# A change to a kernel

A Trainium2 kernel in Tile for eight cores. Each change is traced through the code before it is run; then its result is given, and at the end why.

## The inputs

From the reference program:

~~~python
kernel_name = 'mk_audio_tower_d1_tok_audfeat1024_r4_880198'
~~~

The reference program's inputs, by name, type and shape, before any split over the cores:

~~~text
x: bfloat16 [8, 750, 256]
L0_tok_conv_w: bfloat16 [256, 256, 2]
L0_tok_conv_b: bfloat16 [256]
L0_tok_ln_gamma: bfloat16 [256]
L0_tok_ln_beta: bfloat16 [256]
L0_attn_W_qkv: bfloat16 [256, 3072]
L0_attn_W_out: bfloat16 [1024, 256]
L0_ffn_router_w: bfloat16 [256, 8]
L0_ffn_router_b: bfloat16 [8]
L0_ffn_w1: bfloat16 [8, 256, 2048]
L0_ffn_b1: bfloat16 [8, 2048]
L0_ffn_w2: bfloat16 [8, 1024, 256]
L0_ffn_b2: bfloat16 [8, 256]
~~~

## The kernel

This version passes the check below.

~~~python
from contextlib import ExitStack
import concourse.bass as bass
from concourse import mybir
from concourse.libnrt import PhysicalAddress, get_dma_mask_from_physical, logical_to_physical_core_id
BF = mybir.dt.bfloat16
F32 = mybir.dt.float32
F16 = mybir.dt.float16
I32 = mybir.dt.int32
ALU = mybir.AluOpType
ACT = mybir.ActivationFunctionType
EngineType = mybir.EngineType
AX = mybir.AxisListType
P = 125
NT = 3
T = 375
NE = 8
CAP = 128
EPS = 1e-5
OFF = [0, 500, 375]
def input_shard_spec():
    return {"x": (("core_a", "core_b", "hbm"), None, None)}
def kernel(tc, ins, outs):
    nc = tc.nc
    out = outs[0]
    x = ins["x"]
    with (
        tc.sbuf_pool(name="const", bufs=1) as cp,
        tc.sbuf_pool(name="work", bufs=2) as wp,
        tc.psum_pool(name="psm", bufs=4) as pm,
    ):
        es = ExitStack()
        pb = es.enter_context(tc.psum_pool(name="psb", bufs=2))
        ap_ = es.enter_context(tc.sbuf_pool(name="early", bufs=1))
        def mm_tile(shape, dtype=F32):
            return pm.tile(shape, dtype, name="mm", tag="mm")
        onesf = cp.tile([128, 128], BF, name="onesf")
        nc.vector.memset(onesf[:], 1.0)
        ident = cp.tile([128, 128], BF, name="ident")
        nc.gpsimd.affine_select(
            out=ident[:], in_=onesf[:], pattern=[[-1, 128]], compare_op=ALU.is_equal, fill=0.0, base=0,
            channel_multiplier=1,
        )
        half = cp.tile([128, 128], BF, name="half")
        nc.vector.tensor_scalar(out=half[:], in0=ident[:], scalar1=0.5, scalar2=None, op0=ALU.mult)
        neghalf = cp.tile([128, 1], F32, name="neghalf")
        nc.vector.memset(neghalf[:], -0.5)
        wsrc = cp.tile([128, 512], BF, name="wsrc")
        nc.vector.memset(wsrc[:], 0.0)
        def keep_warm(n, cols=512):
            for _ in range(n):
                w = pm.tile([128, 512], F32, name="mm", tag="mm")
                nc.tensor.matmul(w[:, 0:cols], lhsT=wsrc[:, 0:128], rhs=wsrc[:, 0:cols], start=True, stop=True)
        xv = x[0, :, :].flatten().rearrange("(c p f) -> p c f", c=NT, p=P)
        x_sb = ap_.tile([P, NT, 512], BF, name="x_sb")
        cw_sb = ap_.tile([128, 2, 512], BF, name="cw_sb")
        rows = cp.tile([1, 784], BF, name="rows")
        nc.sync.dma_start(out=x_sb[:, 0, :], in_=xv[:, 0, :])
        nc.scalar.dma_start(
            out=cw_sb[:],
            in_=ins["L0_tok_conv_w"][:, :, :].flatten().rearrange("(c p f) -> p c f", c=2, p=128),
        )
        nc.sync.dma_start(out=x_sb[:, 1:3, :], in_=xv[:, 1:3, :])
        nc.gpsimd.dma_start(out=rows[0:1, 520:776], in_=ins["L0_tok_conv_b"][None, :])
        nc.gpsimd.dma_start(out=rows[0:1, 0:256], in_=ins["L0_tok_ln_gamma"][None, :])
        nc.gpsimd.dma_start(out=rows[0:1, 256:512], in_=ins["L0_tok_ln_beta"][None, :])
        wqkv = ap_.tile([128, 2, 3072], BF, name="wqkv")
        wqv = ins["L0_attn_W_qkv"].rearrange("(k p) f -> p k f", p=128)
        for s3 in (0, 1, 2):
            nc.sync.dma_start(out=wqkv[:, :, s3 * 1024:(s3 + 1) * 1024], in_=wqv[:, :, s3 * 1024:(s3 + 1) * 1024])
        nc.gpsimd.dma_start(out=rows[0:1, 512:520], in_=ins["L0_ffn_router_b"][None, :])
        wout = cp.tile([128, 8, 256], BF, name="wout")
        nc.sync.dma_start(out=wout[:], in_=ins["L0_attn_W_out"].rearrange("(k p) f -> p k f", p=128))
        rw = cp.tile([128, 2, 8], BF, name="rw")
        nc.sync.dma_start(out=rw[:], in_=ins["L0_ffn_router_w"].rearrange("(k p) f -> p k f", p=128))
        b1s = cp.tile([8, 2048], BF, name="b1s")
        nc.sync.dma_start(out=b1s[:], in_=ins["L0_ffn_b1"][:, :])
        b2s = cp.tile([8, 256], BF, name="b2s")
        nc.sync.dma_start(out=b2s[:], in_=ins["L0_ffn_b2"][:, :])
        w1 = cp.tile([128, NE, 2, 2048], BF, name="w1")
        w2 = cp.tile([128, NE, 8, 256], BF, name="w2")
        for e in range(NE):
            nc.sync.dma_start(
                out=w1[:, e, :, :], in_=ins["L0_ffn_w1"][e, :, :].rearrange("(k p) f -> p k f", p=128)
            )
            nc.sync.dma_start(
                out=w2[:, e, :, :], in_=ins["L0_ffn_w2"][e, :, :].rearrange("(k p) f -> p k f", p=128)
            )
        ut = cp.tile([128, 128], BF, name="ut")
        nc.gpsimd.affine_select(
            out=ut[:], in_=onesf[:], pattern=[[1, 128]], compare_op=ALU.is_gt, fill=0.0, base=0,
            channel_multiplier=-1,
        )
        iota = cp.tile([128, NE * CAP], F16, name="iota")
        nc.gpsimd.iota(iota[:], pattern=[[1, NE * CAP]], base=0, channel_multiplier=0,
                       allow_small_or_imprecise_dtypes=True)
        iem8 = cp.tile([128, NE], F32, name="iem8")
        nc.gpsimd.iota(iem8[:], pattern=[[1, NE]], base=-8, channel_multiplier=0,
                       allow_small_or_imprecise_dtypes=True)
        eoff = cp.tile([1, NE], BF, name="eoff")
        nc.gpsimd.iota(eoff[:], pattern=[[CAP, NE]], base=0, channel_multiplier=0,
                       allow_small_or_imprecise_dtypes=True)
        cwt = ap_.tile([128, 2, 2, 256], BF, name="cwt")
        xt = ap_.tile([128, NT, 4, P], BF, name="xt")
        def x_transpose(c):
            tp = mm_tile([128, 4, 128], BF)
            for q in range(4):
                nc.tensor.transpose(tp[:, q, 0:P], x_sb[:, c, q * 128:(q + 1) * 128], ident[0:P, 0:P])
            nc.vector.tensor_copy(xt[:, c, :, :], tp[:, :, 0:P])
        cbig = pb.tile([P, 2, 512], F32, name="cbig", tag="big")
        cbig2 = pb.tile([P, 2, 512], F32, name="cbig", tag="big")
        cps = [cbig[:, 0, 0:256], cbig[:, 1, 0:256], cbig2[:, 0, 0:256]]
        def conv(c):
            ps = cps[c]
            for k in range(2):
                for ih in range(2):
                    q = k * 2 + ih
                    nc.tensor.matmul(ps[:, ih * 128:(ih + 1) * 128], lhsT=xt[:, c, q, :], rhs=half[:],
                                     start=False, stop=False, skip_group_check=True)
                    nc.tensor.matmul(ps, lhsT=xt[:, c, q, :], rhs=cwt[:, k, ih, :], start=False, stop=(q == 3),
                                     skip_group_check=(q != 3))
        with tc.manual_schedule(engines={EngineType.PE}):
            keep_warm(9)
            x_transpose(0)
            cwv = cw_sb[:].rearrange("p c (i k) -> p c k i", k=2)
            for k in range(2):
                tp = mm_tile([128, 2, 256], BF)
                for ih in range(2):
                    for oc in range(2):
                        nc.tensor.transpose(
                            tp[:, ih, oc * 128:(oc + 1) * 128], cwv[:, oc, k, ih * 128:(ih + 1) * 128], ident[:]
                        )
                nc.scalar.copy(cwt[:, k, :, :], tp[:])
            for c in range(NT):
                nc.tensor.matmul(cps[c], lhsT=onesf[0:1, 0:P], rhs=rows[0:1, 520:776], start=True, stop=False)
            for c in range(NT):
                if c + 1 < NT:
                    x_transpose(c + 1)
                conv(c)
        gb = cp.tile([128, 512], F32, name="gb")
        g_ps = mm_tile([128, 512])
        nc.tensor.matmul(g_ps[:], lhsT=onesf[0:1, :], rhs=rows[0:1, 0:512], start=True, stop=True)
        nc.scalar.copy(gb[:], g_ps[:])
        def layernorm_stats(src):
            st = wp.tile([P, nc.vector.BN_STATS_DIM], F32, name="st", bufs=3)
            nc.vector.bn_stats(out=st[:], in_=src)
            mv = wp.tile([P, nc.vector.BN_AGGR_DIM], F32, name="mv", bufs=4)
            nc.vector.bn_aggr(out=mv[:], in_=st[:])
            ve = wp.tile([P, 1], F32, name="ve", bufs=3)
            nc.vector.tensor_scalar(out=ve[:], in0=mv[:, 1:2], scalar1=EPS, scalar2=None, op0=ALU.add)
            rstd = wp.tile([P, 1], F32, name="rstd", bufs=4)
            nc.gpsimd.tensor_tensor(out=rstd[:], in0=ve[:], in1=neghalf[0:P, :], op=ALU.pow)
            return mv, rstd
        h = cp.tile([P, NT, 256], F32, name="h")
        n1 = ap_.tile([P, NT, 256], BF, name="n1")
        nT = ap_.tile([128, 2, T], BF, name="nT")
        stats2 = []
        for c in range(NT):
            mv, rstd = layernorm_stats(cps[c])
            t1 = wp.tile([P, 256], F32, name="t1", bufs=3)
            nc.vector.scalar_tensor_tensor(out=t1[:], in0=cps[c], scalar=mv[:, 0:1], in1=gb[0:P, 0:256],
                                           op0=ALU.subtract, op1=ALU.mult)
            nc.vector.scalar_tensor_tensor(out=h[:, c, :], in0=t1[:], scalar=rstd[:],
                                           in1=gb[0:P, 256:512], op0=ALU.mult, op1=ALU.add)
            stats2.append(layernorm_stats(h[:, c, :]))
        hhi = ap_.tile([P, NT, 256], BF, name="hhi")
        hlo = ap_.tile([P, NT, 256], BF, name="hlo")
        for c in range(NT):
            nc.gpsimd.tensor_copy(hhi[:, c, :], h[:, c, :])
            nc.gpsimd.tensor_tensor(out=hlo[:, c, :], in0=h[:, c, :], in1=hhi[:, c, :], op=ALU.subtract)
        def normalise(dst, dstT, src, st, c):
            nc.vector.tensor_scalar(out=dst[:, c, :], in0=src, scalar1=st[0][:, 0:1], scalar2=st[1][:],
                                    op0=ALU.subtract, op1=ALU.mult)
            tp = mm_tile([128, 2, 128], BF)
            for k in range(2):
                nc.tensor.transpose(tp[:, k, 0:P], dst[:, c, k * 128:(k + 1) * 128], ident[0:P, 0:P])
            nc.scalar.copy(dstT[:, :, c * P:(c + 1) * P], tp[:, :, 0:P])
        for c in range(NT):
            normalise(n1, nT, h[:, c, :], stats2[c], c)
        vaug = cp.tile([P, NT, 16, 65], BF, name="vaug")
        nc.gpsimd.memset(vaug[:, :, :, 64:65], 1.0)
        qk = cp.tile([128, 2, 8, T], BF, name="qk")
        def qk_proj(hp):
            for s in range(2):
                ps = mm_tile([128, T])
                for k in range(2):
                    col = s * 1024 + hp * 128
                    nc.tensor.matmul(ps[:], lhsT=wqkv[:, k, col:col + 128], rhs=nT[:, k, :], start=(k == 0),
                                     stop=(k == 1))
                (nc.scalar.copy if s == 0 else nc.vector.tensor_copy)(qk[:, s, hp, :], ps[:])
        def v_proj(c, half_):
            ps = mm_tile([P, 512])
            for k in range(2):
                col = 2048 + half_ * 512
                nc.tensor.matmul(ps[:], lhsT=nT[:, k, c * P:(c + 1) * P], rhs=wqkv[:, k, col:col + 512],
                                 start=(k == 0), stop=(k == 1))
            (nc.scalar.copy if c == 0 else nc.vector.tensor_copy)(
                vaug[:, c, half_ * 8:(half_ + 1) * 8, 0:64], ps[:].rearrange("p (h d) -> p h d", d=64))
        O = ap_.tile([P, NT, 1024], BF, name="O")
        OT = cp.tile([128, 8, T], BF, name="OT")
        rall = cp.tile([P, 8, 2, 3, 1], F32, name="rall")
        pts = {}
        def scores(hp):
            pt = wp.tile([P, 2, 750], BF, name="pt", bufs=3)
            pts[hp] = pt
            sc1 = pb.tile([P, 2, 512], F32, name="sc", tag="big")
            sc2 = pb.tile([P, 2, 512], F32, name="sc", tag="big")
            for j, dst in ((0, sc1[:, :, 0:375]), (2, sc1[:, :, 375:500]), (1, sc2[:, :, 0:250])):
                lo = j * P
                for hh in range(2):
                    b = hh * 64
                    nc.tensor.matmul(dst[:, hh, :], lhsT=qk[b:b + 64, 1, hp, lo:lo + P],
                                     rhs=qk[b:b + 64, 0, hp, lo:T], start=True, stop=True)
            nc.scalar.activation(out=pt[:, :, 0:500], in_=sc1[:, :, 0:500], func=ACT.Exp, scale=0.125)
            blk = pt[:].rearrange("p h (b f) -> p h b f", b=2)[:, :, :, 0:P]
            nc.gpsimd.affine_select(out=blk, in_=blk, pattern=[[0, 2], [0, 2], [1, P]], compare_op=ALU.is_ge,
                                    fill=0.0, base=0, channel_multiplier=-1)
            nc.scalar.activation(out=pt[:, :, 500:750], in_=sc2[:, :, 0:250], func=ACT.Exp, scale=0.125)
            blk = pt[:, :, 500:500 + P]
            nc.gpsimd.affine_select(out=blk, in_=blk, pattern=[[0, 2], [1, P]], compare_op=ALU.is_ge, fill=0.0,
                                    base=0, channel_multiplier=-1)
        def attend(hp):
            pt = pts.pop(hp)
            av = mm_tile([P, 2, 3, 65])
            for hh in range(2):
                for i in range(3):
                    for j in range(i + 1):
                        o = OFF[j] + (i - j) * P
                        nc.tensor.matmul(av[:, hh, i, :], lhsT=pt[:, hh, o:o + P], rhs=vaug[:, j, hp * 2 + hh, :],
                                         start=(j == 0), stop=(j == i))
            r = rall[:, hp, :, :, :]
            nc.vector.reciprocal(r, av[:, :, :, 64:65])
            nc.vector.tensor_tensor(
                out=O[:, :, hp * 128:(hp + 1) * 128].rearrange("p i (h d) -> p h i d", h=2),
                in0=av[:, :, :, 0:64], in1=r.to_broadcast([P, 2, 3, 64]), op=ALU.mult,
            )
        def o_transpose(hp, src):
            tp = mm_tile([128, 3, 128], BF)
            for i in range(3):
                nc.tensor.transpose(tp[:, i, 0:P], src[:, i, hp * 128:(hp + 1) * 128], ident[0:P, 0:P])
            nc.vector.tensor_copy(OT[:, hp, :].rearrange("p (i t) -> p i t", i=3), tp[:, :, 0:P])
        h2 = cp.tile([P, NT, 256], F32, name="h2")
        n2 = cp.tile([P, NT, 256], BF, name="n2")
        n2T = cp.tile([128, 2, T], BF, name="n2T")
        b1T = cp.tile([128, 16, NE], F32, name="b1T")
        wps = []
        def b1_transpose():
            tp = mm_tile([128, 16, 16], BF)
            for m in range(16):
                nc.tensor.transpose(tp[:, m, 0:8], b1s[:, m * 128:(m + 1) * 128], ident[0:8, 0:8])
            nc.vector.tensor_copy(b1T[:], tp[:, :, 0:8])
        def out_proj(hps_, first, last):
            for c in range(NT):
                if first:
                    nc.tensor.matmul(wps[c], lhsT=ident[0:P, 0:P], rhs=hhi[:, c, :], start=True, stop=False)
                    nc.tensor.matmul(wps[c], lhsT=ident[0:P, 0:P], rhs=hlo[:, c, :], start=False, stop=False)
                for hp in hps_:
                    nc.tensor.matmul(wps[c], lhsT=OT[:, hp, c * P:(c + 1) * P], rhs=wout[:, hp, :], start=False,
                                     stop=(last and hp == hps_[-1]))
        with tc.manual_schedule(engines={EngineType.PE}):
            qk_proj(0)
            scores(0)
            qk_proj(1)
            for c in range(NT):
                v_proj(c, 0)
            for hp in range(8):
                if hp < 7:
                    scores(hp + 1)
                if hp == 6:
                    scr = cp.tile([1, 1], F32, name="scr")
                    nc.scalar.activation(out=scr[:], in_=pts[7][0:1, 0, 740:741], func=ACT.Sigmoid)
                if hp < 6:
                    qk_proj(hp + 2)
                if hp < 3:
                    v_proj(hp, 1)
                if hp:
                    o_transpose(hp - 1, O)
                if hp == 7:
                    wob = pb.tile([P, 2, 512], F32, name="wob", tag="big")
                    wob2 = pb.tile([P, 2, 512], F32, name="wob", tag="big")
                    wps += [wob[:, 0, 0:256], wob[:, 1, 0:256], wob2[:, 0, 0:256]]
                    b1_transpose()
                    out_proj(range(6), True, False)
                attend(hp)
            o_transpose(7, O)
            out_proj(range(6, 8), False, True)
            keep_warm(8)
            st3 = []
            for c in range(NT):
                st3.append(layernorm_stats(wps[c]))
                nc.scalar.copy(h2[:, c, :], wps[c])
            lg = mm_tile([P, NT, NE])
            for c in range(NT):
                normalise(n2, n2T, wps[c], st3[c], c)
                keep_warm(1)
            for c in range(NT):
                nc.tensor.matmul(lg[:, c, :], lhsT=onesf[0:1, 0:P], rhs=rows[0:1, 512:520], start=True, stop=False)
                for k in range(2):
                    nc.tensor.matmul(lg[:, c, :], lhsT=n2T[:, k, c * P:(c + 1) * P], rhs=rw[:, k, :], start=False,
                                     stop=(k == 1))
            keep_warm(4)
        okm = cp.tile([P, 48], F32, name="okm")
        rflat = rall[:].rearrange("p a b c d -> p (a b c d)")
        nc.gpsimd.tensor_scalar(out=okm[:], in0=rflat, scalar1=1e-25, scalar2=None, op0=ALU.is_ge)
        okm2 = cp.tile([P, 48], F32, name="okm2")
        nc.gpsimd.tensor_scalar(out=okm2[:], in0=rflat, scalar1=1e25, scalar2=None, op0=ALU.is_le)
        nc.gpsimd.tensor_tensor(out=okm[:], in0=okm[:], in1=okm2[:], op=ALU.mult)
        bad = cp.tile([P, 1], F32, name="bad")
        nc.vector.tensor_reduce(out=bad[:], in_=okm[:], axis=AX.X, op=ALU.min)
        badb = cp.tile([P, 1], BF, name="badb")
        nc.gpsimd.tensor_scalar(out=badb[:], in0=bad[:], scalar1=-512.0, scalar2=512.0, op0=ALU.mult, op1=ALU.add)
        es.close()
        lp_ = es.enter_context(tc.sbuf_pool(name="late", bufs=1, reuse_waits="tile"))
        pl = es.enter_context(tc.psum_pool(name="psl", bufs=1, reuse_waits="tile"))
        oh = cp.tile([P, NT, NE], BF, name="oh")
        i8 = iem8[0:P, None, :].to_broadcast([P, NT, NE])
        def top1(lg):
            mx = wp.tile([P, NT, 1], F32, name="mx")
            nc.vector.tensor_reduce(out=mx[:], in_=lg[:], axis=AX.X, op=ALU.max)
            ge = wp.tile([P, NT, NE], F32, name="ge")
            nc.vector.tensor_tensor(out=ge[:], in0=lg[:], in1=mx[:].to_broadcast([P, NT, NE]), op=ALU.is_ge)
            nc.vector.tensor_tensor(out=ge[:], in0=ge[:], in1=i8, op=ALU.mult)
            idx = wp.tile([P, NT, 1], F32, name="idx")
            nc.vector.tensor_reduce(out=idx[:], in_=ge[:], axis=AX.X, op=ALU.min)
            nc.vector.tensor_tensor(out=oh[:], in0=i8, in1=idx[:].to_broadcast([P, NT, NE]), op=ALU.is_equal)
        top1(lg)
        cum = mm_tile([P, NT, NE])
        with tc.manual_schedule(engines={EngineType.PE}):
            for c in range(NT):
                nc.tensor.matmul(cum[:, c, :], lhsT=onesf[0:1, 0:P], rhs=eoff[:], start=True, stop=False)
                for c2 in range(c + 1):
                    nc.tensor.matmul(cum[:, c, :], lhsT=(ut if c2 == c else onesf)[0:P, 0:P], rhs=oh[:, c2, :],
                                     start=False, stop=(c2 == c))
        rk = cp.tile([P, NT, NE], F32, name="rk")
        nc.vector.tensor_tensor(out=rk[:], in0=cum[:], in1=oh[:], op=ALU.mult)
        slot = cp.tile([P, NT, 1], F32, name="slot")
        nc.vector.tensor_reduce(out=slot[:], in_=rk[:], axis=AX.X, op=ALU.add)
        cnt = mm_tile([1, NE])
        for c in range(NT):
            nc.tensor.matmul(cnt[:], lhsT=onesf[0:P, 0:1], rhs=oh[:, c, :], start=(c == 0), stop=False)
        nc.tensor.matmul(cnt[:], lhsT=onesf[0:P, 0:1], rhs=badb[:].to_broadcast([P, NE]), start=False, stop=True)
        cnt_i = lp_.tile([1, NE], I32, name="cnt_i")
        nc.vector.tensor_scalar(out=cnt_i[:], in0=cnt[:], scalar1=1.0, scalar2=float(CAP), op0=ALU.max, op1=ALU.min)
        regs = [nc.tensor.alloc_register(name=f"cnt{e}") for e in range(NE)]
        one_r = nc.tensor.alloc_register(name="one")
        nc.tensor.reg_mov(one_r, 1)
        sreg = [nc.tensor.shape_register(e) for e in range(NE)]
        eng = nc.scalar
        rr = [eng.alloc_register(name=f"acnt{e}") for e in range(NE)]
        one = eng.alloc_register(name="aone")
        eng.reg_mov(one, 1)
        asr = [eng.shape_register(e) for e in range(NE)]
        for g in range(2):
            gs = slice(g * 4, g * 4 + 4)
            nc.tensor.load(regs[gs], cnt_i[0:1, gs])
            nc.tensor.move_shape(sreg[gs], [[(one_r, r), (one_r, one_r), (one_r, one_r), (one_r, one_r)]
                                            for r in regs[gs]])
            eng.load(rr[gs], cnt_i[0:1, gs])
            eng.move_shape(asr[gs], [[(one, r), (one, one), (one, one), (one, one)] for r in rr[gs]])
        perm = lp_.tile([P, NT, NE * CAP], BF, name="perm")
        xg = lp_.tile([128, 2, NE * CAP], BF, name="xg")
        for hf in range(2):
            cs = slice(hf * 512, (hf + 1) * 512)
            for c in range(NT):
                nc.vector.tensor_scalar(out=perm[:, c, cs], in0=iota[0:P, cs], scalar1=slot[:, c, :], scalar2=None,
                                        op0=ALU.is_equal)
        def gather(hf):
            cs = slice(hf * 512, (hf + 1) * 512)
            for k in range(2):
                ps = mm_tile([128, 512])
                for c in range(NT):
                    nc.tensor.matmul(ps[:], lhsT=n2[:, c, k * 128:(k + 1) * 128], rhs=perm[:, c, cs], start=(c == 0),
                                     stop=(c == NT - 1))
                (nc.vector.tensor_copy if (hf, k) == (1, 1) else nc.scalar.copy)(xg[:, k, cs], ps[:])
        permT = lp_.tile([128, NE, T], BF, name="permT")
        ohT = lp_.tile([8, NT, P], BF, name="ohT")
        def perm_transpose(c):
            tp = mm_tile([128, NE, 128], BF)
            for e in range(NE):
                nc.tensor.transpose(tp[:, e, 0:P], perm[:, c, e * CAP:(e + 1) * CAP], ident[0:P, 0:P])
            (nc.scalar.copy if c == 1 else nc.vector.tensor_copy)(permT[:, :, c * P:(c + 1) * P], tp[:, :, 0:P])
        def oh_transpose():
            tp = mm_tile([8, NT, 128], BF)
            for c in range(NT):
                nc.tensor.transpose(tp[:, c, 0:P], oh[:, c, :], ident[0:P, 0:P])
            nc.vector.tensor_copy(ohT[:], tp[:, :, 0:P])
        ths = [lp_.tile([128, 4, CAP], F32, name=f"th{i}") for i in range(2)]
        for t_ in ths:
            nc.gpsimd.memset(t_[:], 0.0)
        Y = lp_.tile([128, NE, 256], BF, name="Y")
        every = lp_.tile([P, NT, 8, 256], BF, name="every")
        fin = lp_.tile([P, NT, 256], BF, name="fin")
        hgs = [pl.tile([128, 4, CAP], F32, name=f"hg{i}") for i in range(2)]
        has = [pl.tile([128, 4, CAP], F32, name=f"ha{i}") for i in range(2)]
        for t_ in has:
            nc.scalar.memzero(t_[:])
        zs = {}
        def up(e, hf):
            if hf == 0:
                zs[e] = wp.tile([128, 8, CAP], BF, name="z")
            z, hg, ha, th = zs[e], hgs[hf], has[hf], ths[hf]
            rhs = [xg[:, k, e * CAP:(e + 1) * CAP].shape_from_register(sreg[e]) for k in range(2)]
            for ag, hps in ((1, hg), (0, ha)):
                for m in range(4):
                    col = ag * 1024 + (hf * 4 + m) * 128
                    dst = hps[:, m, :].shape_from_register(sreg[e])
                    for k in range(2):
                        nc.tensor.matmul(dst, lhsT=w1[:, e, k, col:col + 128], rhs=rhs[k], start=(k == 0),
                                         stop=(k == 1))
            for m in range(4):
                q = hf * 4 + m
                nc.scalar.activation(out=th[:, m, :].shape_from_register(asr[e]),
                                     in_=hg[:, m, :].shape_from_register(asr[e]), func=ACT.Sigmoid,
                                     bias=b1T[:, 8 + q, e:e + 1])
                nc.vector.scalar_tensor_tensor(out=z[:, q, :], in0=ha[:, m, :], scalar=b1T[:, q, e:e + 1],
                                               in1=th[:, m, :], op0=ALU.add, op1=ALU.mult)
        def down(e):
            yps = mm_tile([128, 256])
            z = zs.pop(e)
            for m in range(8):
                nc.tensor.matmul(yps[:], lhsT=z[:, m, :], rhs=w2[:, e, m, :], start=(m == 0), stop=(m == 7))
            nc.scalar.copy(Y[:, e, :], yps[:])
        def combine(e):
            for c in range(NT):
                nc.tensor.matmul(fps[c][:], lhsT=permT[:, e, c * P:(c + 1) * P], rhs=Y[:, e, :], start=False,
                                 stop=(e == NE - 1))
        with tc.manual_schedule(engines={EngineType.PE}):
            gather(0)
            gather(1)
            for e in range(NE + 2):
                if e < NE:
                    up(e, 0)
                if 2 <= e:
                    combine(e - 2)
                if e < NE:
                    up(e, 1)
                if e == 0:
                    for c in range(NT):
                        perm_transpose(c)
                    oh_transpose()
                if e == 1:
                    fps = []
                    for c in range(NT):
                        ps = mm_tile([P, 256])
                        nc.tensor.matmul(ps[:], lhsT=ohT[:, c, :], rhs=b2s[:], start=True, stop=False)
                        fps.append(ps)
                if 1 <= e <= NE:
                    down(e - 1)
            for c in range(NT):
                nc.vector.tensor_tensor(out=fin[:, c, :], in0=fps[c][:], in1=h2[:, c, :], op=ALU.add)
        ov = out.rearrange("r (c p) d -> p c r d", p=P)
        with tc.collective(replica_groups=[list(range(8))], shared_outs=[every[:]], sems=NT) as cc:
            for arm in tc.SwitchCoreId([EngineType.Pool, EngineType.SP], n=128):
                me = arm.pa.phys
                base = arm.logical - arm.logical % 8
                rank = arm.logical % 8
                if rank:
                    dst = logical_to_physical_core_id(base)
                    pa = PhysicalAddress.from_phys(dst, node_id=arm.node_id_4)
                    for c in range(NT):
                        cc.remote_dma(
                            every[:, c, rank, :], fin[:, c, :], remote_sem=cc.sems[c], pid=pa.pnc,
                            routing_id=pa.rid, dma_engine_mask=get_dma_mask_from_physical(me, dst),
                        )
                else:
                    cc.wait_entry_barrier(synchronizes=[every[:]])
                    nc.sync.dma_start(out=ov[:, :, 0, :], in_=fin[:])
                    for c in range(NT):
                        inc = 0
                        for r in range(1, 8):
                            m = get_dma_mask_from_physical(logical_to_physical_core_id(base + r), me)
                            inc += bin(m).count("1")
                        cc.wait_inc(cc.sems[c], inc, acquire=[every[:, c, 1:8, :]])
                        nc.sync.dma_start(out=ov[:, c, 1:8, :], in_=every[:, c, 1:8, :])
        es.close()
~~~

## The check

Each version is built for the chip and then run in the instruction-level simulator with its race detector on. The run must end, and the outputs must be finite and agree with the reference within bounds. A version can fail by a data race, a semaphore race, a deadlock, NaN or inf, wrong values, a read of memory that it has not written, or a refusal by the build. The simulator fills memory that was never written with NaN and refuses most reads of bytes that still belong to an earlier tile. Tile gives a tile its slot at its first write; tiles of one tag take their slots in the order in which the code first writes them, while other ready work may be reordered; a deadlock over slots is found when the kernel is built. The race detector takes semaphore waits and drains, with what follows from them, as order. Queue order serves between TensorE's matmuls and transposes, except in the row-tile case below; on another engine it does not order a compute instruction's write after an earlier compute instruction's read, whatever the distance. It also counts as data races, when nothing orders them, two engines on one PSUM bank and 32-partition quadrant, reads included; two matmuls from different row tiles of one tiling mode into one bank and quadrant; and two Pool instructions in which different Q7 cores both read or both write the same 16 partitions, the cores being counted from each operand's start partition. A wait on an engine's compute instruction covers its earlier compute instructions. Most reads of SBUF or PSUM bytes last written under another tensor's name are refused, padding included.

## Change 1, to the kernel above

~~~diff
--- before.py
+++ after.py
@@ -60,14 +60,17 @@
             in_=ins["L0_tok_conv_w"][:, :, :].flatten().rearrange("(c p f) -> p c f", c=2, p=128),
         )
         nc.sync.dma_start(out=x_sb[:, 1:3, :], in_=xv[:, 1:3, :])
-        nc.gpsimd.dma_start(out=rows[0:1, 520:776], in_=ins["L0_tok_conv_b"][None, :])
-        nc.gpsimd.dma_start(out=rows[0:1, 0:256], in_=ins["L0_tok_ln_gamma"][None, :])
-        nc.gpsimd.dma_start(out=rows[0:1, 256:512], in_=ins["L0_tok_ln_beta"][None, :])
+        nc.scalar.dma_start(out=rows[0:1, 520:776], in_=ins["L0_tok_conv_b"][None, :])
+        nc.scalar.dma_start(out=rows[0:1, 0:256], in_=ins["L0_tok_ln_gamma"][None, :])
+        nc.scalar.dma_start(out=rows[0:1, 256:512], in_=ins["L0_tok_ln_beta"][None, :])
         wqkv = ap_.tile([128, 2, 3072], BF, name="wqkv")
         wqv = ins["L0_attn_W_qkv"].rearrange("(k p) f -> p k f", p=128)
         for s3 in (0, 1, 2):
             nc.sync.dma_start(out=wqkv[:, :, s3 * 1024:(s3 + 1) * 1024], in_=wqv[:, :, s3 * 1024:(s3 + 1) * 1024])
-        nc.gpsimd.dma_start(out=rows[0:1, 512:520], in_=ins["L0_ffn_router_b"][None, :])
+        rbp = cp.tile([128, NT, NE], BF, name="rbp")
+        nc.gpsimd.memset(rbp[:], 0.0)
+        for c in range(NT):
+            nc.gpsimd.dma_start(out=rbp[0:1, c, :], in_=ins["L0_ffn_router_b"][None, :])
         wout = cp.tile([128, 8, 256], BF, name="wout")
         nc.sync.dma_start(out=wout[:], in_=ins["L0_attn_W_out"].rearrange("(k p) f -> p k f", p=128))
         rw = cp.tile([128, 2, 8], BF, name="rw")
@@ -96,16 +99,24 @@
         iem8 = cp.tile([128, NE], F32, name="iem8")
         nc.gpsimd.iota(iem8[:], pattern=[[1, NE]], base=-8, channel_multiplier=0,
                        allow_small_or_imprecise_dtypes=True)
-        eoff = cp.tile([1, NE], BF, name="eoff")
-        nc.gpsimd.iota(eoff[:], pattern=[[CAP, NE]], base=0, channel_multiplier=0,
+        zrow = cp.tile([128, NT * NE], BF, name="zrow")
+        nc.gpsimd.memset(zrow[:], 0.0)
+        eoff = cp.tile([128, NT, NE], BF, name="eoff")
+        nc.gpsimd.memset(eoff[:], 0.0)
+        nc.gpsimd.iota(eoff[0:1, :, :], pattern=[[0, NT], [CAP, NE]], base=0, channel_multiplier=0,
                        allow_small_or_imprecise_dtypes=True)
+        pidx = cp.tile([128, NE], F32, name="pidx")
+        nc.gpsimd.iota(pidx[:], pattern=[[CAP, NE]], base=0, channel_multiplier=1,
+                       allow_small_or_imprecise_dtypes=True)
+        identh = cp.tile([128, 128], F16, name="identh")
+        nc.gpsimd.tensor_copy(identh[:], ident[:])
         cwt = ap_.tile([128, 2, 2, 256], BF, name="cwt")
         xt = ap_.tile([128, NT, 4, P], BF, name="xt")
         def x_transpose(c):
             tp = mm_tile([128, 4, 128], BF)
             for q in range(4):
                 nc.tensor.transpose(tp[:, q, 0:P], x_sb[:, c, q * 128:(q + 1) * 128], ident[0:P, 0:P])
-            nc.vector.tensor_copy(xt[:, c, :, :], tp[:, :, 0:P])
+            (nc.scalar.copy if c else nc.vector.tensor_copy)(xt[:, c, :, :], tp[:, :, 0:P])
         cbig = pb.tile([P, 2, 512], F32, name="cbig", tag="big")
         cbig2 = pb.tile([P, 2, 512], F32, name="cbig", tag="big")
         cps = [cbig[:, 0, 0:256], cbig[:, 1, 0:256], cbig2[:, 0, 0:256]]
@@ -119,7 +130,7 @@
                     nc.tensor.matmul(ps, lhsT=xt[:, c, q, :], rhs=cwt[:, k, ih, :], start=False, stop=(q == 3),
                                      skip_group_check=(q != 3))
         with tc.manual_schedule(engines={EngineType.PE}):
-            keep_warm(9)
+            keep_warm(4)
             x_transpose(0)
             cwv = cw_sb[:].rearrange("p c (i k) -> p c k i", k=2)
             for k in range(2):
@@ -129,7 +140,7 @@
                         nc.tensor.transpose(
                             tp[:, ih, oc * 128:(oc + 1) * 128], cwv[:, oc, k, ih * 128:(ih + 1) * 128], ident[:]
                         )
-                nc.scalar.copy(cwt[:, k, :, :], tp[:])
+                (nc.vector.tensor_copy if k else nc.scalar.copy)(cwt[:, k, :, :], tp[:])
             for c in range(NT):
                 nc.tensor.matmul(cps[c], lhsT=onesf[0:1, 0:P], rhs=rows[0:1, 520:776], start=True, stop=False)
             for c in range(NT):
@@ -140,42 +151,74 @@
         g_ps = mm_tile([128, 512])
         nc.tensor.matmul(g_ps[:], lhsT=onesf[0:1, :], rhs=rows[0:1, 0:512], start=True, stop=True)
         nc.scalar.copy(gb[:], g_ps[:])
-        def layernorm_stats(src):
-            st = wp.tile([P, nc.vector.BN_STATS_DIM], F32, name="st", bufs=3)
-            nc.vector.bn_stats(out=st[:], in_=src)
-            mv = wp.tile([P, nc.vector.BN_AGGR_DIM], F32, name="mv", bufs=4)
-            nc.vector.bn_aggr(out=mv[:], in_=st[:])
-            ve = wp.tile([P, 1], F32, name="ve", bufs=3)
-            nc.vector.tensor_scalar(out=ve[:], in0=mv[:, 1:2], scalar1=EPS, scalar2=None, op0=ALU.add)
-            rstd = wp.tile([P, 1], F32, name="rstd", bufs=4)
-            nc.gpsimd.tensor_tensor(out=rstd[:], in0=ve[:], in1=neghalf[0:P, :], op=ALU.pow)
-            return mv, rstd
+        class LN:
+            def __init__(self, src):
+                self.src = src
+            def stats(self):
+                self.st = wp.tile([P, nc.vector.BN_STATS_DIM], F32, name="st", bufs=4)
+                nc.vector.bn_stats(out=self.st[:], in_=self.src)
+            def aggr(self):
+                mv = wp.tile([P, nc.vector.BN_AGGR_DIM], F32, name="mv", bufs=6)
+                nc.vector.bn_aggr(out=mv[:], in_=self.st[:])
+                rstd = wp.tile([P, 1], F32, name="rstd", bufs=6)
+                nc.gpsimd.scalar_tensor_tensor(out=rstd[:], in0=mv[:, 1:2], scalar=EPS, in1=neghalf[0:P, :],
+                                               op0=ALU.add, op1=ALU.pow)
+                self.mu, self.rstd = mv[:, 0:1], rstd[:]
+            def apply(self, dst):
+                nc.vector.tensor_scalar(out=dst, in0=self.src, scalar1=self.mu, scalar2=self.rstd,
+                                        op0=ALU.subtract, op1=ALU.mult)
+            def apply_act(self, dst):
+                nb = wp.tile([P, 1], F32, name="nb", bufs=3)
+                nc.gpsimd.scalar_tensor_tensor(out=nb[:], in0=self.mu, scalar=-1.0, in1=self.rstd,
+                                               op0=ALU.mult, op1=ALU.mult)
+                nc.scalar.activation(out=dst, in_=self.src, func=ACT.Identity, bias=nb[:], scale=self.rstd)
+        def transpose_to(dstT, src, c):
+            tp = mm_tile([128, 2, 128], BF)
+            for k in range(2):
+                nc.tensor.transpose(tp[:, k, 0:P], src[:, c, k * 128:(k + 1) * 128], ident[0:P, 0:P])
+            nc.scalar.copy(dstT[:, :, c * P:(c + 1) * P], tp[:, :, 0:P])
         h = cp.tile([P, NT, 256], F32, name="h")
         n1 = ap_.tile([P, NT, 256], BF, name="n1")
         nT = ap_.tile([128, 2, T], BF, name="nT")
-        stats2 = []
-        for c in range(NT):
-            mv, rstd = layernorm_stats(cps[c])
-            t1 = wp.tile([P, 256], F32, name="t1", bufs=3)
-            nc.vector.scalar_tensor_tensor(out=t1[:], in0=cps[c], scalar=mv[:, 0:1], in1=gb[0:P, 0:256],
+        la = [LN(cps[c]) for c in range(NT)]
+        lb = [LN(h[:, c, :]) for c in range(NT)]
+        t1s = [wp.tile([P, 256], F32, name="t1", bufs=3) for c in range(NT)]
+        def ln_t(c):
+            nc.vector.scalar_tensor_tensor(out=t1s[c][:], in0=cps[c], scalar=la[c].mu, in1=gb[0:P, 0:256],
                                            op0=ALU.subtract, op1=ALU.mult)
-            nc.vector.scalar_tensor_tensor(out=h[:, c, :], in0=t1[:], scalar=rstd[:],
+        def ln_h(c):
+            nc.vector.scalar_tensor_tensor(out=h[:, c, :], in0=t1s[c][:], scalar=la[c].rstd,
                                            in1=gb[0:P, 256:512], op0=ALU.mult, op1=ALU.add)
-            stats2.append(layernorm_stats(h[:, c, :]))
+        with tc.manual_schedule(engines={EngineType.DVE}):
+            la[0].stats()
+            la[1].stats()
+            la[0].aggr()
+            ln_t(0)
+            la[1].aggr()
+            la[2].stats()
+            ln_h(0)
+            ln_t(1)
+            la[2].aggr()
+            lb[0].stats()
+            ln_h(1)
+            lb[0].aggr()
+            ln_t(2)
+            lb[1].stats()
+            ln_h(2)
+            lb[1].aggr()
+            lb[2].stats()
+            lb[0].apply_act(n1[:, 0, :])
+            transpose_to(nT, n1, 0)
+            lb[2].aggr()
+            lb[1].apply(n1[:, 1, :])
+            transpose_to(nT, n1, 1)
+            lb[2].apply(n1[:, 2, :])
+            transpose_to(nT, n1, 2)
         hhi = ap_.tile([P, NT, 256], BF, name="hhi")
         hlo = ap_.tile([P, NT, 256], BF, name="hlo")
         for c in range(NT):
             nc.gpsimd.tensor_copy(hhi[:, c, :], h[:, c, :])
             nc.gpsimd.tensor_tensor(out=hlo[:, c, :], in0=h[:, c, :], in1=hhi[:, c, :], op=ALU.subtract)
-        def normalise(dst, dstT, src, st, c):
-            nc.vector.tensor_scalar(out=dst[:, c, :], in0=src, scalar1=st[0][:, 0:1], scalar2=st[1][:],
-                                    op0=ALU.subtract, op1=ALU.mult)
-            tp = mm_tile([128, 2, 128], BF)
-            for k in range(2):
-                nc.tensor.transpose(tp[:, k, 0:P], dst[:, c, k * 128:(k + 1) * 128], ident[0:P, 0:P])
-            nc.scalar.copy(dstT[:, :, c * P:(c + 1) * P], tp[:, :, 0:P])
-        for c in range(NT):
-            normalise(n1, nT, h[:, c, :], stats2[c], c)
         vaug = cp.tile([P, NT, 16, 65], BF, name="vaug")
         nc.gpsimd.memset(vaug[:, :, :, 64:65], 1.0)
         qk = cp.tile([128, 2, 8, T], BF, name="qk")
@@ -248,8 +291,8 @@
             for m in range(16):
                 nc.tensor.transpose(tp[:, m, 0:8], b1s[:, m * 128:(m + 1) * 128], ident[0:8, 0:8])
             nc.vector.tensor_copy(b1T[:], tp[:, :, 0:8])
-        def out_proj(hps_, first, last):
-            for c in range(NT):
+        def out_proj(cs_, hps_, first, last):
+            for c in cs_:
                 if first:
                     nc.tensor.matmul(wps[c], lhsT=ident[0:P, 0:P], rhs=hhi[:, c, :], start=True, stop=False)
                     nc.tensor.matmul(wps[c], lhsT=ident[0:P, 0:P], rhs=hlo[:, c, :], start=False, stop=False)
@@ -262,9 +305,8 @@
             qk_proj(1)
             for c in range(NT):
                 v_proj(c, 0)
-            for hp in range(8):
-                if hp < 7:
-                    scores(hp + 1)
+            for hp in range(7):
+                scores(hp + 1)
                 if hp == 6:
                     scr = cp.tile([1, 1], F32, name="scr")
                     nc.scalar.activation(out=scr[:], in_=pts[7][0:1, 0, 740:741], func=ACT.Sigmoid)
@@ -274,29 +316,37 @@
                     v_proj(hp, 1)
                 if hp:
                     o_transpose(hp - 1, O)
-                if hp == 7:
-                    wob = pb.tile([P, 2, 512], F32, name="wob", tag="big")
-                    wob2 = pb.tile([P, 2, 512], F32, name="wob", tag="big")
-                    wps += [wob[:, 0, 0:256], wob[:, 1, 0:256], wob2[:, 0, 0:256]]
+                if hp == 5:
                     b1_transpose()
-                    out_proj(range(6), True, False)
                 attend(hp)
+            wob = pb.tile([P, 2, 512], F32, name="wob", tag="big")
+            wob2 = pb.tile([P, 2, 512], F32, name="wob", tag="big")
+            wps += [wob[:, 0, 0:256], wob[:, 1, 0:256], wob2[:, 0, 0:256]]
+            out_proj((0, 1), range(6), True, False)
+            attend(7)
+            o_transpose(6, O)
+            out_proj((2,), range(6), True, False)
             o_transpose(7, O)
-            out_proj(range(6, 8), False, True)
+            out_proj(range(NT), (6,), False, False)
+            out_proj(range(NT), (7,), False, True)
             keep_warm(8)
-            st3 = []
-            for c in range(NT):
-                st3.append(layernorm_stats(wps[c]))
+            lc = [LN(wps[c]) for c in range(NT)]
+            for c in range(NT):
+                lc[c].stats()
+                lc[c].aggr()
+            lg = mm_tile([P, NT, NE])
+            for c in range(NT):
+                lc[c].apply(n2[:, c, :])
+                transpose_to(n2T, n2, c)
+                keep_warm(2 - c // 2)
+            for c in range(NT):
                 nc.scalar.copy(h2[:, c, :], wps[c])
-            lg = mm_tile([P, NT, NE])
-            for c in range(NT):
-                normalise(n2, n2T, wps[c], st3[c], c)
-                keep_warm(1)
-            for c in range(NT):
-                nc.tensor.matmul(lg[:, c, :], lhsT=onesf[0:1, 0:P], rhs=rows[0:1, 512:520], start=True, stop=False)
+            nc.tensor.matmul(lg[:], lhsT=onesf[:, 0:P], rhs=rbp[:], start=True, stop=False)
+            for c in range(NT):
                 for k in range(2):
                     nc.tensor.matmul(lg[:, c, :], lhsT=n2T[:, k, c * P:(c + 1) * P], rhs=rw[:, k, :], start=False,
-                                     stop=(k == 1))
+                                     stop=False, skip_group_check=True)
+            nc.tensor.matmul(lg[:], lhsT=onesf[:, 0:P], rhs=zrow[:], start=False, stop=True)
             keep_warm(4)
         okm = cp.tile([P, 48], F32, name="okm")
         rflat = rall[:].rearrange("p a b c d -> p (a b c d)")
@@ -325,11 +375,12 @@
         top1(lg)
         cum = mm_tile([P, NT, NE])
         with tc.manual_schedule(engines={EngineType.PE}):
-            for c in range(NT):
-                nc.tensor.matmul(cum[:, c, :], lhsT=onesf[0:1, 0:P], rhs=eoff[:], start=True, stop=False)
-                for c2 in range(c + 1):
-                    nc.tensor.matmul(cum[:, c, :], lhsT=(ut if c2 == c else onesf)[0:P, 0:P], rhs=oh[:, c2, :],
-                                     start=False, stop=(c2 == c))
+            nc.tensor.matmul(cum[:], lhsT=onesf[:, 0:P], rhs=eoff[:], start=True, stop=False)
+            nc.tensor.matmul(cum[:, 1:3, :], lhsT=onesf[0:P, 0:P], rhs=oh[:, 0:2, :], start=False, stop=False,
+                             skip_group_check=True)
+            nc.tensor.matmul(cum[:, 2, :], lhsT=onesf[0:P, 0:P], rhs=oh[:, 0, :], start=False, stop=False,
+                             skip_group_check=True)
+            nc.tensor.matmul(cum[:], lhsT=ut[0:P, 0:P], rhs=oh[:], start=False, stop=True)
         rk = cp.tile([P, NT, NE], F32, name="rk")
         nc.vector.tensor_tensor(out=rk[:], in0=cum[:], in1=oh[:], op=ALU.mult)
         slot = cp.tile([P, NT, 1], F32, name="slot")
@@ -373,11 +424,18 @@
                 (nc.vector.tensor_copy if (hf, k) == (1, 1) else nc.scalar.copy)(xg[:, k, cs], ps[:])
         permT = lp_.tile([128, NE, T], BF, name="permT")
         ohT = lp_.tile([8, NT, P], BF, name="ohT")
-        def perm_transpose(c):
-            tp = mm_tile([128, NE, 128], BF)
+        slot16 = lp_.tile([P, NT, 1], F16, name="slot16")
+        slotb = lp_.tile([128, T], F16, name="slotb")
+        nc.vector.tensor_copy(slot16[:], slot[:])
+        def perm_transposed():
+            ps = mm_tile([128, T])
+            for c in range(NT):
+                nc.tensor.matmul(ps[:, c * P:(c + 1) * P], lhsT=slot16[:, c, :].to_broadcast([P, 128]),
+                                 rhs=identh[0:P, 0:P], start=True, stop=True)
+            nc.scalar.copy(slotb[:], ps[:])
             for e in range(NE):
-                nc.tensor.transpose(tp[:, e, 0:P], perm[:, c, e * CAP:(e + 1) * CAP], ident[0:P, 0:P])
-            (nc.scalar.copy if c == 1 else nc.vector.tensor_copy)(permT[:, :, c * P:(c + 1) * P], tp[:, :, 0:P])
+                nc.gpsimd.tensor_scalar(out=permT[:, e, :], in0=slotb[:], scalar1=pidx[:, e:e + 1], scalar2=None,
+                                        op0=ALU.is_equal)
         def oh_transpose():
             tp = mm_tile([8, NT, 128], BF)
             for c in range(NT):
@@ -424,6 +482,7 @@
                 nc.tensor.matmul(fps[c][:], lhsT=permT[:, e, c * P:(c + 1) * P], rhs=Y[:, e, :], start=False,
                                  stop=(e == NE - 1))
         with tc.manual_schedule(engines={EngineType.PE}):
+            keep_warm(4)
             gather(0)
             gather(1)
             for e in range(NE + 2):
@@ -434,8 +493,7 @@
                 if e < NE:
                     up(e, 1)
                 if e == 0:
-                    for c in range(NT):
-                        perm_transpose(c)
+                    perm_transposed()
                     oh_transpose()
                 if e == 1:
                     fps = []
~~~

### Trace

1. Hunks in order.
 - `rows` loads for conv bias, gamma and beta move from the gpsimd to the scalar queue. Router bias moves from `rows[512:520]` to the new `rbp [128,3,8]`, with a memset and three row-0 DMAs.
 - New `zrow`, `eoff [128,3,8]`, `pidx`, `identh` (F16).
 - x_transpose evacuation goes to ScalarE for c=1,2; the `cwt` k=1 copy goes to VectorE; keep_warm 9 to 4.
 - The LN class replaces layernorm_stats/normalise: tags `st` 4, `mv` 6, `rstd` 6, `nb` 3, `t1` 3; a manual DVE schedule is added.
 - out_proj takes a c-list; the hp loop runs 0..6; `wob` comes after attend(6); b1_transpose is at hp 5.
 - Router logits and `cum` become whole-tile groups with a start matmul, partial adds and a closing matmul.
 - `permT` is built from a broadcast slot (`slot16`, `slotb`, Pool is_equal) instead of transposes.
 - keep_warm(4) before the gathers.

2. `rows`: 520:776, 0:256 and 256:512 are still written. Columns 512:520 are now unwritten; are they read? Readers are `rows[0:1, 520:776]` and `rows[0:1, 0:512]`. Neither touches the gap.

3. `rbp`: the memset over 128 partitions precedes DMAs into row 0, a write after write that Tile tracks. Bias K=128: `lhsT=onesf[:, 0:P]` is [128,125], `rhs=rbp[:]` is [128,3,8], zeros except row 0, so every output row gets the bias. `lg[:]` is [125,3,8], 24 columns. Shapes agree.

4. `eoff`: a 128-partition memset, then an iota on partition 0. Do different Q7 cores both write the same 16 partitions? Both operands start at partition 0, so core 0 serves partition 0 in both. `[[0, NT],[CAP, NE]]` gives e*128 for each c; up to 896 is exact in bf16 (7×128). `pidx` holds e*128+p in F32, up to 1023. `identh` copies bf16 `ident` to F16, SBUF to SBUF on Pool, reading what the Pool affine_select wrote on the same partitions.

5. x_transpose: `nc.scalar.copy` reads PSUM bf16 [128,4,125] into SBUF, a legal ScalarE read. The k=1 `cwt` copy on VectorE is likewise legal. The `mm` tag has 4 slots and each tile is released by its copy. keep_warm tiles have no reader and are freed by their matmul. The conv groups are untouched; `cps[0]` and `cps[1]` occupy separate 2 KiB banks.

6. Pool `scalar_tensor_tensor(in0=mv[:,1:2], scalar=EPS, in1=neghalf, add, pow)`: SBUF operands only, giving (var+eps)^-0.5. The earlier `tensor_tensor` pow on Pool was accepted, and two ALU ops on Pool were accepted in the `badb` line. The Trainium skill does not list a Pool refusal for this form. `nb` = (mu·-1)·rstd, and `activation(Identity, bias=nb, scale=rstd)` yields rstd·x − mu·rstd, the normalised value. Scale and bias may be [P,1] pointers on ScalarE, as the Trainium skill's ScalarE page states.

7. Manual DVE order. `la[0].stats, la[1].stats, la[0].aggr, ln_t(0), la[1].aggr, la[2].stats, ln_h(0), ...`: could a DVE instruction wait on something behind it? ln_h(0) needs rstd0 from Pool, which needs aggr(0), earlier. ln_h(0) precedes lb[0].stats; ln_h(1) needs t1s[1], written just before lines earlier; ln_h(2) needs ln_t(2), earlier. lb[0].aggr follows lb[0].stats. lb[1].apply needs rstd from lb[1].aggr, earlier; lb[2].apply follows lb[2].aggr. la[2].stats waits for conv(2): the PE's conv(2) needs `xt` for c=2 (ScalarE) and `cwt` k=1 (DVE, in code before this block). Does manual scheduling hold that copy behind the block? It precedes the block in code and is a dependency of it, so it goes first.

8. Slots. `st`: order la0, la1, la2, lb0, lb1, lb2; four buffers. The fifth, lb1, reuses la0's slot, whose aggr came earlier. The sixth reuses la1's, aggr'd earlier. `mv` and `rstd` have six: la0..2 and lb0..2 fill them exactly. lc0 then reuses la0's, last read by ln_t(0) and ln_h(0), both done long before. lc2 takes la2's. `t1s` are created up front but each takes a slot at first write; three slots for three tiles. `nb` is used once.

9. Is `la[c].mu` set before use? ln_t(0) follows la[0].aggr in Python; ln_t(1) follows la[1].aggr; ln_t(2) follows la[2].aggr. lb[0].apply_act follows lb[0].aggr. No attribute is missing.

10. transpose_to inside the DVE block is PE work under automatic order. The `mm` tag order is g_ps, three transposes, then qk_proj. Each is freed by a ScalarE or VectorE copy. cbig readers (bn_stats and ln_t) finish before scores(0) takes `big`.

11. `pb` tag `big`, two slots of 2 banks (4 banks) plus four mm banks make 8. scores(7) at hp=6 takes both slots, followed in PE order by o_transpose(5), attend(6), then `wob`, `wob2`. `wob` waits for exp of sc1, which waits on scores. `pt` has three buffers: scores(7) writes pts[7] into pts[4]'s slot; attend(4) ran at hp=4. Fine. out_proj((0,1), range(6)) needs OT for hp 0..5: o_transpose(hp-1) at hp=1..6 covers 0..5. hhi/hlo are ready. Then attend(7), o_transpose(6), out_proj((2,), 0..5), o_transpose(7), then hp 6 and 7. `stop=(last and hp == hps_[-1])` with tuple (7,) closes each group; c=0,1,2 each in its own bank. Each c has start only once: c 0,1 in the first call, c 2 later.

12. mm tag for this stretch: attend(6) av, attend(7) av, tp6, tp7: each evacuated by DVE. attend(7) needs Pool masking of pts[7]; PE waits, no cycle. `scr` reads `pts[7][0:1,0,740:741]`, column within 500:750, written by the exp of sc2. b1_transpose at hp=5 reads `b1s` and `ident`.

13. lc: the three stats/aggr pairs are in automatic DVE order. `lg = mm_tile` is created before transposes but first written after them, so its slot comes in that order. keep_warm(2,2,1). `lc[c].apply` on DVE and `h2` copy on ScalarE read the same PSUM bank; engines on one bank are a conflict, yet the Tile page says same-bank pairs within a tensor are serialised. `wob[:,0]` and `wob[:,1]` are in distinct banks.

14. `lg` group: first matmul start=True clears bits of the bank on quadrants 0..3 and sets 24 columns. The six partial matmuls start=False accumulate on set bits. Final zrow adds 0. All 128-row contraction, so one row tile. `zrow` is [128,24] flat while lg is [125,3,8]: the free shapes differ, 24 against 3×8. Does the builder object? Element counts agree, and matmuls like `rhs=vaug[...]` do not decide it; `ps[:]` [128,512] had same shapes. In the passing code, `transpose(tp[:, q, 0:P])` also gives matching ranks. A matmul maps a stream of 24 columns onto 24 output elements, so values hold; the Trainium skill does not say that ranks must agree. A small refusal risk remains.

15. `cum`: eoff start over all three c; `cum[:,1:3] += ones·oh[0:2]` gives c=1 oh0, c=2 oh1; `cum[:,2] += oh0`; `ut` part adds each own chunk. Result c=2: off+oh0+oh1+ut·oh2, as before. K=128 then K=125: the same full row tile.

16. perm_transposed: `lhsT=slot16[:, c, :].to_broadcast([P,128])` is [125,128] with a step of 0 in the free dim; `rhs=identh[0:P,0:P]` F16. Output [128,125] = slot[t] in every row. Slot up to 1023 is exact in F16, below 2048. Three start=True groups in one bank on disjoint columns: a later start clears bits only, and each group is one matmul, so data stays. Copy to slotb F16 exact. Broadcast stationary already appears as rhs for `badb`; here it is lhsT, and the Trainium skill allows column steps −1,023..1,024 for fast weight load, 0 included.

17. Pool `tensor_scalar` slotb [128,375] against F32 `pidx[:, e:e+1]`, is_equal: permT[p,e,t]=1 where slot=e*128+p, the transpose of perm. Pool touches SBUF only. Eight ops write separate e ranges. Could a slot value exceed the expert's 128? Then perm would route into another expert identically in both versions.

18. PE deadlock check: at e=0 perm_transposed comes after up(0,1); slotb copy on ScalarE comes after; combine(0) at e=2 waits Pool, no PE dependency backward. mm slots: fps hold three of four from e=1, down uses the fourth, as before. perm_transposed and oh_transpose tiles free before that. keep_warm(4) before gather uses free slots: `cum`, `cnt` are read by DVE.

19. Space: eight 8-bank PSUM use is unchanged; late pool gains slotb 750 B and slot16 6 B; cp adds under 1 KiB, and `wp` under 200 B. Is SBUF near the limit? w1 is 65,536 B and w2 32,768 B. cp: wout 4,096, qk 12,000, OT 6,000, vaug 6,240, h and h2 3,072 each, n2 1,536, n2T 1,500, b1s 4,096, iota 2,048, gb 2,048, rows 1,568, remaining small tiles about 5 KiB: near 151 KB. Late: perm 6,144, xg 4,096, permT 6,000, ths 4,096, Y 4,096, every 12,288, fin 1,536, ohT 750: about 39 KB. wp: pt 9,000, z 4,096, t1 3,072. Total near 207 KB against about 208 KiB. Early is x_sb 3,072, cw_sb 2,048, wqkv 12,288, cwt 2,048, xt 3,000, n1 1,536, nT 1,500, O 6,144, hhi/hlo 3,072: about 34.7 KB, smaller than late. The margin is close, so it is added in step 20.

20. cp bytes: onesf, ident, half, ut 1,024; wsrc 1,024; rows 1,568; wout 4,096; rw 32; b1s 4,096; b2s 512; w1 65,536; w2 32,768; iota 2,048; identh 256; gb 2,048; h, h2 6,144; vaug 6,240; qk 12,000; OT 6,000; n2 1,536; n2T 1,500; b1T 512; rall 192; okm pair 384; about 500 for the rest. Sum ≈150,000. Late ≈39,800 with slotb. wp ≈16,168 plus about 1,000 for small tiles. Total ≈207,000, about 6 KB below the limit of about 212,800. In step 19 `w1` per partition was 8×2×2048×2 = 65,536, confirmed; w2 8×8×256×2 = 32,768, confirmed. It fits.

21. Late-pool reuse: slot16 and slotb are written wholly before reading; `reuse_waits="tile"` orders them against early readers. `ps`, copied whole into `slotb[128,T]`, is filled by three 125-column blocks, and identh's rows 0:P are written.

22. No step closed on a fault. The riskiest new access is the broadcast-slot matmul into one bank with three starts, closed by `start=True, stop=True` on disjoint columns; next is the flat `zrow` against [125,3,8] and the Pool two-op pow. The forecast is a pass, with build refusal as the leading alternative.

Verdict before the run: it passes the check (chance of passing: 80 in 100).

### Result

The version was refused by the build.

~~~text
ValueError: I-269: Engine Pool is invalid for TensorScalarPtr instruction. Must be DVE. A scalar_tensor_tensor runs only on the Vector engine (DVE), and the compiler refuses the program. Use nc.vector.scalar_tensor_tensor
~~~

## Trying a fix

The message says that a `scalar_tensor_tensor` was issued on Pool, while this instruction, `TensorScalarPtr` in the message, runs only on DVE. The change writes it on Pool in two places: in `LN.aggr`, where EPS is added to `mv[:, 1:2]` and raised to `neghalf`, and in `LN.apply_act`, where `nb` is formed from `self.mu`, -1.0 and `self.rstd`. The build stops before any execution, likely at the `aggr` line, which is issued first. Two ALU ops in the `badb` line are a `tensor_scalar`, so they did not support step 6. This repair forms the same values from instructions Pool accepts. `tensor_scalar` with an immediate and `tensor_tensor` both already run there in the passing kernel. Splitting each call on Pool leaves the manual DVE order as written.

~~~diff
--- before.py
+++ after.py
@@ -162,6 +162,7 @@
                 nc.vector.bn_aggr(out=mv[:], in_=self.st[:])
                 rstd = wp.tile([P, 1], F32, name="rstd", bufs=6)
-                nc.gpsimd.scalar_tensor_tensor(out=rstd[:], in0=mv[:, 1:2], scalar=EPS, in1=neghalf[0:P, :],
-                                               op0=ALU.add, op1=ALU.pow)
+                ve = wp.tile([P, 1], F32, name="ve", bufs=3)
+                nc.gpsimd.tensor_scalar(out=ve[:], in0=mv[:, 1:2], scalar1=EPS, scalar2=None, op0=ALU.add)
+                nc.gpsimd.tensor_tensor(out=rstd[:], in0=ve[:], in1=neghalf[0:P, :], op=ALU.pow)
                 self.mu, self.rstd = mv[:, 0:1], rstd[:]
             def apply(self, dst):
@@ -170,6 +171,6 @@
             def apply_act(self, dst):
                 nb = wp.tile([P, 1], F32, name="nb", bufs=3)
-                nc.gpsimd.scalar_tensor_tensor(out=nb[:], in0=self.mu, scalar=-1.0, in1=self.rstd,
-                                               op0=ALU.mult, op1=ALU.mult)
+                nc.gpsimd.tensor_tensor(out=nb[:], in0=self.mu, in1=self.rstd, op=ALU.mult)
+                nc.gpsimd.tensor_scalar(out=nb[:], in0=nb[:], scalar1=-1.0, scalar2=None, op0=ALU.mult)
                 nc.scalar.activation(out=dst, in_=self.src, func=ACT.Identity, bias=nb[:], scale=self.rstd)
         def transpose_to(dstT, src, c):
~~~

Both refused calls are gone, and their values are unchanged: (var + EPS)^-0.5 and -(mu * rstd). The three `ve` slots were there before the change and are freed by the Pool pow itself, so neither space nor slot order should break. A fault hidden by the first refusal remains possible: the flat `zrow` of 24 columns against `lg[:]` of 3 by 8, the broadcast `slot16` as `lhsT`, or the Pool compare with a pointer scalar. A pass is more likely than not. Chance of passing: 70 in 100.

The patched version passed the check.

The run confirms that the patched version builds and passes, though it was not run on a chip. It cures the fault and keeps both computations on Pool, adding no wait to the DVE order. It gives up the fusion: each call is now two Pool instructions, with a `ve` tile in `LN.aggr`. No Pool `scalar_tensor_tensor` is left in the printed code.

## Why change 1 failed

The rule comes from the build: a `scalar_tensor_tensor` may be issued only on the Vector engine. Opcode and engine alone decide it; operands, shapes and schedule play no part. In the first kernel every `scalar_tensor_tensor` was issued as `nc.vector`, and the Pool pow was a plain `tensor_tensor`, which protected these lines.

On a chip. The build refuses this version, so no program exists and nothing reaches a chip.

The trace in hindsight. Step 6 went wrong. It inferred from Pool's accepted `tensor_tensor` pow and two-op `tensor_scalar` that a Pool `scalar_tensor_tensor` was legal, and took its own failure to find a refusal for permission. The instruction itself was new to Pool: the first kernel issues it only through `nc.vector`, and its Pool compute calls are `tensor_scalar`, `tensor_tensor`, `tensor_copy`, `iota`, `memset` and `affine_select`. That pattern was visible, though it is evidence and not the rule. The same step treated `nb` as arithmetic only, overlooking the same opcode there.

Step 9 holds, but it checked only that the attributes are set before use, not whether the engine that makes them may run the instruction. Step 22 ranked the "Pool two-op pow" as a lesser risk, the nearest the trace came; its forecast of a pass was false, though it named build refusal as the leading alternative.

Step 14 suspected the flat `zrow` against `[125,3,8]`, and step 16 examined the broadcast `slot16` as `lhsT`. The patched version keeps both, and the Pool compare against `pidx`, and passes. Step 16 has one slip that does not decide the result: it calls the `badb` broadcast a stationary operand, but as `rhs` it is the moving one, so it was no precedent for a broadcast `lhsT`.

To carry over. When a change issues an instruction on an engine that did not run it before, whether by moving it or by fusing others, check the instruction itself against the engine, not just its operands and ALU ops: `scalar_tensor_tensor` is refused on Pool, while `tensor_scalar` with two ops and `tensor_tensor` are accepted there.
